# A change to a kernel

A Trainium2 kernel in Tile for eight cores. Each change is traced through the code before it is run; then its result is given, and at the end why.

## The inputs

From the reference program:

~~~python
kernel_name = 'mk_seq_postln_d1_jaxref_r2_a62a91'
~~~

The reference program's inputs, by name, type and shape, before any split over the cores:

~~~text
L0_attn_x: bfloat16 [4, 2048, 512]
L0_attn_fwd_log_real: bfloat16 [128]
L0_attn_fwd_imag: bfloat16 [128]
L0_attn_fwd_B_real: bfloat16 [128, 512]
L0_attn_fwd_B_imag: bfloat16 [128, 512]
L0_attn_fwd_C_real: bfloat16 [512, 128]
L0_attn_fwd_C_imag: bfloat16 [512, 128]
L0_attn_fwd_D: bfloat16 [512]
L0_attn_fwd_log_Delta: bfloat16 [128]
L0_attn_bwd_log_real: bfloat16 [128]
L0_attn_bwd_imag: bfloat16 [128]
L0_attn_bwd_B_real: bfloat16 [128, 512]
L0_attn_bwd_B_imag: bfloat16 [128, 512]
L0_attn_bwd_C_real: bfloat16 [512, 128]
L0_attn_bwd_C_imag: bfloat16 [512, 128]
L0_attn_bwd_D: bfloat16 [512]
L0_attn_bwd_log_Delta: bfloat16 [128]
L0_ffn_weight: bfloat16 [512, 512]
~~~

## The kernel

This version passes the check below.

~~~python
import math
from concourse import bass, mybir
from concourse.libnrt import PhysicalAddress, get_dma_mask_from_physical, logical_to_physical_core_id
BF = mybir.dt.bfloat16
F32 = mybir.dt.float32
I32 = mybir.dt.int32
ACTF = mybir.ActivationFunctionType
ALU = mybir.AluOpType
ENG = mybir.EngineType
H = 512
P = 128
ROWS = 1024
M = ROWS // 2
NCH = 8
CP = M // NCH
TWO_PI = 6.2831850
PI = 3.1415925
RND = 12582912.0
def input_shard_spec():
    return {"L0_attn_x": (("core_a", "core_b"), "hbm", None)}
def _popcount(mask):
    return bin(mask).count("1")
def kernel(tc, ins, outs):
    nc = tc.nc
    out = outs[0][:, :, :]
    x = ins["L0_attn_x"][:, :, :]
    V, S, G, T = nc.vector, nc.scalar, nc.gpsimd, nc.tensor
    dirs = ("fwd", "bwd")
    with (
        tc.sbuf_pool(name="const", bufs=1) as cp,
        tc.sbuf_pool(name="work", bufs=3) as wp,
        tc.psum_pool(name="psg", bufs=3) as pg,
        tc.psum_pool(name="psy", bufs=4) as py,
        tc.psum_pool(name="pss", bufs=1) as pss,
    ):
        def const(shape, dt, name):
            return cp.tile(shape, dt, name=name)
        def small(name, n=2):
            return const([P, n], F32, name)
        ms_cm = tc.manual_schedule(engines={ENG.PE, ENG.Activation, ENG.DVE, ENG.Pool, ENG.SP})
        ms_cm.__enter__()
        warm = const([P, H], BF, "warm")
        V.memset(warm[:], 0.0)
        dummy = small("dummy", 1)
        prm = const([P, 3, 3], BF, "prm")
        xr = [const([P, H], BF, f"xr{c}") for c in range(NCH)]
        braw = const([P, 2, 2, H], BF, "braw")
        craw = const([P, 2, 2, 4, P], BF, "craw")
        draw = const([P, 3, 4], BF, "draw")
        wr = const([P, 4, H], BF, "wr")
        col = lambda ap: ap.rearrange("(p o) -> p o", o=1)
        for i, name, eng in ((0, "log_Delta", S), (1, "log_real", nc.sync), (2, "imag", G)):
            for d in range(2):
                eng.dma_start(out=prm[:, i, d:d + 1], in_=col(ins[f"L0_attn_{dirs[d]}_{name}"][:]))
        S.activation(out=dummy[:], in_=warm[:, 0:1], func=ACTF.Exp)
        halfS = nc.sync.partition_id() & 1
        def load_x(c):
            src = halfS * (NCH - 1 - 2 * c) + c
            nc.sync.dma_start(out=xr[c][:], in_=x[0, bass.ds(src * P, P), :])
        for c in range(4):
            load_x(c)
        for d in range(2):
            for i, part in enumerate(("real", "imag")):
                nc.sync.dma_start(out=braw[:, d, i, :], in_=ins[f"L0_attn_{dirs[d]}_B_{part}"][:, :])
        for c in range(4, NCH):
            load_x(c)
        nc.sync.dma_start(out=wr[:], in_=ins["L0_ffn_weight"][:, :].rearrange("(c p) i -> p c i", p=P))
        for d in range(2):
            for i, part in enumerate(("real", "imag")):
                nc.sync.dma_start(
                    out=craw[:, d, i, :, :],
                    in_=ins[f"L0_attn_{dirs[d]}_C_{part}"][:, :].rearrange("(c p) s -> p c s", p=P),
                )
        for d in range(2):
            with nc.allow_non_contiguous_dma(reason="512 values, one per partition and column"):
                nc.sync.dma_start(out=draw[:, d, :], in_=ins[f"L0_attn_{dirs[d]}_D"][:].rearrange("(c p) -> p c", p=P))
        ident = const([P, 2, P], BF, "ident")
        G.memset(ident[:], 1.0)
        G.affine_select(out=ident[:, 0, :], in_=ident[:, 0, :], pattern=[[-1, P]], compare_op=ALU.is_equal,
                        fill=0.0, base=0, channel_multiplier=1)
        G.affine_select(out=ident[:, 1, :], in_=ident[:, 1, :], pattern=[[1, P]], compare_op=ALU.is_equal,
                        fill=0.0, base=-(P - 1), channel_multiplier=1)
        eye = ident[:, 0, :]
        neye = const([P, P], BF, "neye")
        G.tensor_scalar(out=neye[:], in0=eye, scalar1=-1.0, scalar2=None, op0=ALU.mult)
        tI = const([P, 2, M + 1], F32, "tI")
        G.iota(tI[:, 0, :], pattern=[[2, M + 1]], base=0, channel_multiplier=0, allow_small_or_imprecise_dtypes=True)
        G.iota(tI[:, 1, :], pattern=[[-2, M + 1]], base=2 * M, channel_multiplier=0, allow_small_or_imprecise_dtypes=True)
        ones_f = const([P, P], F32, "ones_f")
        V.memset(ones_f[:], 1.0)
        ones_b = const([P, 1], BF, "ones_b")
        V.memset(ones_b[:], 1.0 / H)
        pi_c = const([P, 1], F32, "pi_c")
        V.memset(pi_c[:], PI / 2)
        mhalf = const([P, 1], F32, "mhalf")
        V.memset(mhalf[:], -0.5)
        jneg = const([P, P], BF, "jneg")
        V.memset(jneg[:], -1.0 / H)
        halfV = V.partition_id() & 1
        halfT = T.partition_id() & 1
        halfG = G.partition_id() & 1
        wps = pss.tile([P, H], F32, tag="s", name="wps")
        for _ in range(7):
            T.matmul(wps[:], lhsT=warm[:, 0:P], rhs=warm[:], start=True, stop=True)
        flip = const([P, P], BF, "flip")
        V.tensor_copy(out=flip[:], in_=ident[:, bass.ds(halfV, 1), :].rearrange("p o c -> p (o c)"))
        sel = const([P, 3, 2], F32, "sel")
        for i in range(3):
            V.tensor_copy(out=prm[:, i, 2:3], in_=prm[:, i, 0:1])
            V.tensor_copy(out=sel[:, i, :], in_=prm[:, i, bass.ds(halfV, 2)])
        im = sel[:, 2, :]
        da = const([P, 2, 2], F32, "da")
        dl, a = da[:, 0, :], da[:, 1, :]
        S.activation(out=dl, in_=sel[:, 0, :], func=ACTF.Exp)
        S.activation(out=a, in_=sel[:, 1, :], func=ACTF.Exp)
        f, f0, f1 = small("f"), small("f0"), small("f1")
        adl, r, r2 = small("adl"), small("r"), small("r2")
        phs, tr = small("phs", 2), small("tr", 4)
        mag, q1, q2, tiny = small("mag"), small("q1"), small("q2"), small("tiny")
        sre, sim, den, rden, q3 = small("sre"), small("sim"), small("den"), small("rden"), small("q3")
        V.tensor_tensor(out=adl[:], in0=a, in1=dl, op=ALU.mult)
        V.scalar_tensor_tensor(out=f[:], in0=im, scalar=1.0 / (2 * math.pi), in1=dl, op0=ALU.mult, op1=ALU.mult)
        V.tensor_tensor(out=mag[:], in0=a, in1=a, op=ALU.mult)
        S.activation(out=r[:], in_=adl[:], func=ACTF.Exp, scale=-1.0)
        V.tensor_scalar(out=f1[:], in0=f[:], scalar1=RND, scalar2=RND, op0=ALU.add, op1=ALU.subtract)
        V.tensor_tensor(out=q1[:], in0=im, in1=im, op=ALU.mult)
        V.tensor_tensor(out=f0[:], in0=f[:], in1=f1[:], op=ALU.subtract)
        S.activation(out=tr[:, 0:2], in_=f0[:], func=ACTF.Sin, scale=TWO_PI)
        ph = const([P, 2, 2, M + 1], F32, "ph")
        tab = const([P, 2, 3, M + 1], BF, "tab")
        def phases(d):
            G.tensor_scalar(out=ph[:, d, 0, :], in0=tI[:, d, :], scalar1=f0[:, d:d + 1], scalar2=0.0, op0=ALU.mult, op1=ALU.add)
            G.tensor_scalar(out=ph[:, d, 1, :], in0=ph[:, d, 0, :], scalar1=1.0, scalar2=RND, op0=ALU.mult, op1=ALU.add)
            G.tensor_scalar(out=ph[:, d, 1, :], in0=ph[:, d, 1, :], scalar1=-RND, scalar2=1.0, op0=ALU.add, op1=ALU.mult)
            G.tensor_tensor(out=ph[:, d, 0, :], in0=ph[:, d, 0, :], in1=ph[:, d, 1, :], op=ALU.subtract)
        phases(0)
        V.tensor_tensor(out=mag[:], in0=mag[:], in1=q1[:], op=ALU.add)
        V.scalar_tensor_tensor(out=phs[:], in0=f0[:], scalar=-1.0, in1=f0[:], op0=ALU.mult, op1=ALU.max)
        S.activation(out=tr[:, 2:4], in_=phs[:], func=ACTF.Sin, scale=-TWO_PI, bias=pi_c[:])
        V.tensor_scalar(out=tiny[:], in0=mag[:], scalar1=1e-12, scalar2=None, op0=ALU.is_lt)
        V.tensor_tensor(out=r2[:], in0=r[:], in1=r[:], op=ALU.mult)
        V.scalar_tensor_tensor(out=q1[:], in0=a, scalar=1e-6, in1=tiny[:], op0=ALU.add, op1=ALU.mult)
        V.tensor_tensor(out=q2[:], in0=im, in1=tiny[:], op=ALU.mult)
        V.tensor_tensor(out=sre[:], in0=q1[:], in1=a, op=ALU.subtract)
        V.tensor_tensor(out=sim[:], in0=q2[:], in1=im, op=ALU.subtract)
        V.tensor_tensor(out=den[:], in0=sre[:], in1=sre[:], op=ALU.mult)
        V.tensor_tensor(out=q3[:], in0=sim[:], in1=sim[:], op=ALU.mult)
        V.tensor_tensor(out=den[:], in0=den[:], in1=q3[:], op=ALU.add)
        V.reciprocal(out=rden[:], in_=den[:])
        V.tensor_tensor(out=sre[:], in0=sre[:], in1=rden[:], op=ALU.mult)
        V.tensor_tensor(out=sim[:], in0=sim[:], in1=rden[:], op=ALU.mult)
        lre, lim = small("lre"), small("lim")
        cf = const([P, 2, 2], F32, "cf")
        u1, u2, u3, u4 = small("u1"), small("u2"), small("u3"), small("u4")
        V.tensor_tensor(out=lre[:], in0=r[:], in1=tr[:, 2:4], op=ALU.mult)
        V.tensor_tensor(out=lim[:], in0=r[:], in1=tr[:, 0:2], op=ALU.mult)
        V.scalar_tensor_tensor(out=u1[:], in0=lre[:], scalar=-1.0, in1=sre[:], op0=ALU.add, op1=ALU.mult)
        V.scalar_tensor_tensor(out=u3[:], in0=lre[:], scalar=-1.0, in1=sim[:], op0=ALU.add, op1=ALU.mult)
        V.tensor_tensor(out=u2[:], in0=lim[:], in1=sim[:], op=ALU.mult)
        V.tensor_tensor(out=u4[:], in0=lim[:], in1=sre[:], op=ALU.mult)
        V.tensor_tensor(out=cf[:, 0, :], in0=u1[:], in1=u2[:], op=ALU.subtract)
        V.tensor_tensor(out=cf[:, 1, :], in0=u3[:], in1=u4[:], op=ALU.add)
        rb = [const([P, 2, 2, P], BF, f"rb{d}") for d in range(2)]
        def diags(d, e):
            for (i, j, c) in ((0, 0, 0), (0, 1, 1), (1, 0, 1), (1, 1, 0)):
                e.tensor_scalar(out=rb[d][:, i, j, :], in0=neye[:] if (i, j) == (1, 0) else eye, scalar1=cf[:, c, d:d + 1],
                                scalar2=1.0, op0=ALU.mult, op1=ALU.mult)
        diags(0, V)
        xT = const([P, 2, 4, ROWS // 2], BF, "xT")
        xT2 = xT[:].rearrange("p h k (m two) -> p h k two m", two=2)
        def transpose_x(i, e):
            pt = py.tile([P, 4, 2, P], BF, tag="y", name="pt")
            for s_ in range(2):
                for k in range(4):
                    T.transpose(pt[:, k, s_, :], xr[2 * i + s_][:, k * P:(k + 1) * P], flip[:])
            e(out=xT[:, i // 2, :, (i % 2) * 256:(i % 2 + 1) * 256], in_=pt[:].rearrange("p k s c -> p k (s c)"))
        WB = [const([P, 4, 2, P], BF, f"WB{d}") for d in range(2)]
        def weights_b(d, e0, e1):
            slot = halfT if d == 0 else 1 - halfT
            for kk, e in ((0, e0), (2, e1)):
                pb = pg.tile([P, 2, 2, P], F32, tag="g", name="pb")
                for k in (kk, kk + 1):
                    for i in range(2):
                        T.matmul(pb[:, k - kk, :, :].rearrange("p a b -> p (a b)"),
                                 lhsT=braw[:, bass.ds(slot, 1), i, k * P:(k + 1) * P].rearrange("p o c -> p (o c)"),
                                 rhs=rb[d][:, i, :, :].rearrange("p a b -> p (a b)"), start=(i == 0), stop=(i == 1))
                (S.copy if e is S else V.tensor_copy)(out=WB[d][:, kk:kk + 2, :, :], in_=pb[:])
        z = const([P, 2, 2, M + 1], BF, "z")
        HM = M // 2
        zin = const([P, 2, 2, M], BF, "zin")
        vv = const([P, 2, 2, M], BF, "vv")
        def xh(k, par, lo, n):
            h, lo = lo // HM, lo % HM
            return xT2[:, h, k, par, lo:lo + n]
        def project_skipped(d, lo, n):
            ms = slice(lo, lo + n)
            pv = py.tile([P, 2, n], F32, tag="y", name="pv")
            for c in range(2):
                for k in range(4):
                    T.matmul(pv[:, c, :], lhsT=WB[d][:, k, 1 - c, :], rhs=xh(k, d, lo, n), start=(k == 0), stop=(k == 3))
            S.copy(out=vv[:, d, :, ms], in_=pv[:])
        def project(d, lo, n):
            ms = slice(lo, lo + n)
            pu = py.tile([P, 2, n], F32, tag="y", name="pu")
            for c in range(2):
                for k in range(4):
                    T.matmul(pu[:, c, :], lhsT=WB[d][:, k, c, :], rhs=xh(k, 1 - d, lo, n), start=(k == 0), stop=False)
                T.matmul(pu[:, c, :], lhsT=dL[d][:, 0, :], rhs=vv[:, d, 1 - c, ms], start=False, stop=False)
                T.matmul(pu[:, c, :], lhsT=dL[d][:, 2 - c, :], rhs=vv[:, d, c, ms], start=False, stop=True)
            uv = const([P, 2, n], BF, f"uv{d}_{lo}")
            S.copy(out=uv[:], in_=pu[:])
            return uv
        def rotate(d, lo, n, uv, e1=V, e2=V):
            off = lo + (1 if d == 0 else 0)
            ts_ = slice(off, off + n)
            t1 = wp.tile([P, 2, n], BF, tag="t1", name="t1")
            t2 = wp.tile([P, 2, n], BF, tag="t2", name="t2")
            e1.tensor_tensor(out=t1[:], in0=tab[:, d, 1:3, ts_], in1=uv[:, 0:1, :].to_broadcast([P, 2, n]), op=ALU.mult)
            e2.tensor_tensor(out=t2[:], in0=tab[:, d, 0:2, ts_], in1=uv[:, 1:2, :].to_broadcast([P, 2, n]), op=ALU.mult)
            V.tensor_tensor(out=zin[:, d, :, lo:lo + n], in0=t1[:], in1=t2[:], op=ALU.add)
        def table_abs(d, e):
            if e is S:
                S.activation(out=ph[:, d, 1, :], in_=ph[:, d, 0, :], func=ACTF.Abs)
            else:
                V.scalar_tensor_tensor(out=ph[:, d, 1, :], in0=ph[:, d, 0, :], scalar=-1.0, in1=ph[:, d, 0, :], op0=ALU.mult, op1=ALU.max)
        def table_cos(d):
            S.activation(out=tab[:, d, 1, :], in_=ph[:, d, 1, :], func=ACTF.Sin, scale=-TWO_PI, bias=pi_c[:])
        def table_sin(d):
            S.activation(out=tab[:, d, 0, :], in_=ph[:, d, 0, :], func=ACTF.Sin, scale=TWO_PI)
        def table_nsin(d):
            (V if d == 0 else G).tensor_scalar(out=tab[:, d, 2, :], in0=tab[:, d, 0, :], scalar1=-1.0, scalar2=1.0, op0=ALU.mult, op1=ALU.mult)
        CT = [const([P, 2, H], BF, f"CT{d}") for d in range(2)]
        dL = [const([P, 3, P], BF, f"dL{d}") for d in range(2)]
        dD = [const([P, 4, P], BF, f"dD{d}") for d in range(2)]
        drf = const([P, 2, 4], F32, "drf")
        def diag_d(d):
            for k in range(4):
                G.tensor_scalar(out=dD[d][:, k, :], in0=eye, scalar1=drf[:, d, k:k + 1], scalar2=1.0, op0=ALU.mult, op1=ALU.mult)
        def diag_l(d):
            for j_, (c, src) in enumerate(((lre, eye), (lim, eye), (lim, neye[:]))):
                G.tensor_scalar(out=dL[d][:, j_, :], in0=src, scalar1=c[:, d:d + 1], scalar2=1.0, op0=ALU.mult, op1=ALU.mult)
        diag_l(0)
        transpose_x(0, S.copy)
        transpose_x(1, S.copy)
        halfA = S.partition_id() & 1
        for _ in range(3):
            T.matmul(wps[:], lhsT=warm[:, 0:P], rhs=warm[:], start=True, stop=True)
        weights_b(0, V, S)
        table_sin(0)
        phases(1)
        transpose_x(2, V.tensor_copy)
        transpose_x(3, V.tensor_copy)
        table_abs(0, V)
        project_skipped(0, 0, HM)
        table_cos(0)
        table_nsin(0)
        project_skipped(0, HM, HM)
        asum = small("asum", 1)
        wv = wr[:].rearrange("p a b -> p (a b)")
        V.tensor_reduce(out=asum[:], in_=wv, op=ALU.add, axis=mybir.AxisListType.X, apply_absolute_value=True)
        uvA0 = project(0, 0, HM)
        diags(1, G)
        wsum = small("wsum", 1)
        wsc, nwsc, thr, nthr = small("wsc", 1), small("nwsc", 1), small("thr", 1), small("nthr", 1)
        table_sin(1)
        uvA1 = project(0, HM, HM)
        pa_ = pss.tile([P, 1], F32, tag="s", name="pa_")
        T.matmul(pa_[:], lhsT=ones_f[:], rhs=asum[:], start=True, stop=True)
        S.copy(out=wsum[:], in_=pa_[:])
        diag_l(1)
        def scan_a(hh):
            for c in range(2):
                V.tensor_tensor_scan(out=z[:, 0, c, 1 + hh * HM:1 + (hh + 1) * HM], data0=r2[:, 0:1].to_broadcast([P, HM]),
                                     data1=zin[:, 0, c, hh * HM:(hh + 1) * HM],
                                     initial=0.0 if hh == 0 else z[:, 0, c, HM:HM + 1], op0=ALU.mult, op1=ALU.add)
        QM = M // 4
        tn = const([P, 4, H], BF, "tn")
        tp = const([P, 4, H], BF, "tp")
        M2 = const([P, 4, H], BF, "M2")
        mrow = const([P, H], BF, "mrow")
        cmean = small("cmean", 4)
        def output_weights(d):
            slot = halfT if d == 0 else 1 - halfT
            pool, tag = ((pg, "g"), (py, "y"))[d]
            pc = pool.tile([P, 2, H], BF, tag=tag, name="pc")
            for i in range(2):
                for k in range(4):
                    T.transpose(pc[:, i, k * P:(k + 1) * P],
                                craw[:, bass.ds(slot, 1), i, k, :].rearrange("p o c -> p (o c)"), eye)
            return pc
        def output_weights_out(d, pc):
            S.copy(out=CT[d][:, 0, :], in_=pc[:, 0, :])
            S.activation(out=CT[d][:, 1, :], in_=pc[:, 1, :], func=ACTF.Copy, scale=-1.0)
        rotate(0, 0, HM, uvA0)
        scan_a(0)
        weights_b(1, S, S)
        pc0 = output_weights(0)
        table_abs(1, S)
        table_cos(1)
        project_skipped(1, HM, HM)
        pc1 = output_weights(1)
        uvq = {}
        uvq[3] = project(1, 3 * QM, QM)
        S.activation(out=dummy[:], in_=warm[:, 0:1], func=ACTF.Gelu)
        output_weights_out(0, pc0)
        project_skipped(1, 0, HM)
        uvq[2] = project(1, 2 * QM, QM)
        output_weights_out(1, pc1)
        rotate(0, HM, HM, uvA1, V, G)
        scan_a(1)
        G.tensor_scalar(out=wsc[:], in0=wsum[:], scalar1=1.0 / (H * H), scalar2=1e-5, op0=ALU.mult, op1=ALU.max)
        G.tensor_scalar(out=thr[:], in0=wsc[:], scalar1=0.5, scalar2=1.0, op0=ALU.mult, op1=ALU.mult)
        G.tensor_scalar(out=nthr[:], in0=wsc[:], scalar1=-0.5, scalar2=1.0, op0=ALU.mult, op1=ALU.mult)
        G.tensor_scalar(out=nwsc[:], in0=wsc[:], scalar1=-1.0, scalar2=1.0, op0=ALU.mult, op1=ALU.mult)
        G.tensor_copy(out=draw[:, 2, :], in_=draw[:, 0, :])
        G.tensor_copy(out=drf[:], in_=draw[:, bass.ds(halfG, 2), :])
        diag_d(0)
        table_nsin(1)
        cs = const([P, 2], BF, "cs")
        cr = const([P, 2], BF, "cr")
        e1, e2 = small("e1"), small("e2")
        V.tensor_tensor(out=e1[:], in0=tab[:, 0, 0:2, M], in1=z[:, 0, 0, M:M + 1].to_broadcast([P, 2]), op=ALU.mult)
        V.tensor_tensor(out=e2[:], in0=tab[:, 0, 1:3, M], in1=z[:, 0, 1, M:M + 1].to_broadcast([P, 2]), op=ALU.mult)
        V.tensor_tensor(out=cs[:], in0=e1[:], in1=e2[:], op=ALU.add)
        recv = [const([P, 7, H], BF, f"recv{c}") for c in range(NCH)]
        mine = [const([P, H], BF, f"mine{c}") for c in range(NCH)]
        cc_cm = tc.collective(replica_groups=[list(range(8))], shared_outs=[cr[:]] + [t[:] for t in recv], sems=NCH + 1)
        cc = cc_cm.__enter__()
        def place(arm):
            rank = arm.logical % 8
            base = arm.logical - rank
            return rank, base
        for arm in tc.SwitchCoreId([ENG.Pool], n=128):
            rank, base = place(arm)
            peer = logical_to_physical_core_id(base + (rank ^ 1), arm.node_id_4, trn_type="TRN2")
            mask = get_dma_mask_from_physical(int(arm) % 128, peer)
            pa = PhysicalAddress.from_phys(peer, node_id=arm.node_id_4)
            cc.remote_dma(cr[:], cs[:], remote_sem=cc.sems[NCH], pid=pa.pnc, routing_id=pa.rid, dma_engine_mask=mask)
            cc.wait_inc(cc.sems[NCH], _popcount(mask), acquire=[cr[:]])
        V.tensor_scalar(out=tp[:], in0=wr[:], scalar1=thr[:], scalar2=wsc[:], op0=ALU.is_gt, op1=ALU.mult)
        V.tensor_scalar(out=tn[:], in0=wr[:], scalar1=nthr[:], scalar2=nwsc[:], op0=ALU.is_lt, op1=ALU.mult)
        rotate(1, 3 * QM, QM, uvq[3], G, V)
        diag_d(1)
        pn = pss.tile([P, 4], F32, tag="s", name="pn")
        for i in range(4):
            for n, t_ in enumerate((tp, tn)):
                for o in range(4):
                    T.matmul(pn[:, i:i + 1], lhsT=t_[:, o, i * P:(i + 1) * P], rhs=ones_b[:], start=(n == 0 and o == 0), stop=(n == 1 and o == 3))
        def ffn_block(i):
            pm = pg.tile([P, 4, P], F32, tag="g", name="pm")
            for o in range(4):
                for n, t_ in enumerate((tp, tn)):
                    T.matmul(pm[:, o, :], lhsT=t_[:, o, i * P:(i + 1) * P], rhs=eye, start=(n == 0), stop=(n == 1 and o != i))
                if o == i:
                    T.matmul(pm[:, o, :], lhsT=eye, rhs=eye, start=False, stop=True)
            src = pm[:].rearrange("p a b -> p (a b)")
            if i in (0, 3):
                V.tensor_scalar(out=M2[:, i, :], in0=src, scalar1=cmean[:, i:i + 1], scalar2=None, op0=ALU.add)
            else:
                S.activation(out=M2[:, i, :], in_=src, func=ACTF.Identity, bias=cmean[:, i:i + 1])
        def center_rows():
            pr = pg.tile([P, H], F32, tag="g", name="pr")
            for i in range(4):
                T.matmul(pr[:], lhsT=jneg[:], rhs=M2[:, i, :], start=(i == 0), stop=(i == 3))
            S.copy(out=mrow[:], in_=pr[:])
        def center_apply(i):
            V.tensor_tensor(out=M2[:, i, :], in0=M2[:, i, :], in1=mrow[:], op=ALU.add)
        G.memset(z[:, 0, :, 0:1], 0.0)
        V.tensor_copy(out=z[:, 1, ::-1, M], in_=cr[:])
        XO = CP + 2
        W1 = CP + 1
        xc, g0, s1, st2, pq, ps, sm, px = {}, {}, {}, {}, {}, {}, {}, {}
        def states(i):
            lo, hi = i * CP, (i + 1) * CP
            xc[i] = wp.tile([P, 2, 2, 2 * CP + 6], BF, tag="xc", name="xc", bufs=4)
            t3 = wp.tile([P, 2, 2, W1], BF, tag="t3", name="t3")
            t4 = wp.tile([P, 2, 2, W1], BF, tag="t4", name="t4")
            js = slice(lo, hi + 1)
            def scan(c):
                init = cr[:, 1 - c:2 - c] if i == NCH - 1 else z[:, 1, c, hi:hi + 1]
                V.tensor_tensor_scan(out=z[:, 1, c, lo:hi][:, ::-1], data0=r2[:, 1:2].to_broadcast([P, CP]),
                                     data1=zin[:, 1, c, lo:hi][:, ::-1], initial=init, op0=ALU.mult, op1=ALU.add)
            return [
                lambda: scan(0),
                lambda: scan(1),
                lambda: V.tensor_tensor(out=t3[:], in0=tab[:, :, 0:2, js], in1=z[:, :, 0:1, js].to_broadcast([P, 2, 2, W1]), op=ALU.mult),
                lambda: V.tensor_tensor(out=t4[:], in0=tab[:, :, 1:3, js], in1=z[:, :, 1:2, js].to_broadcast([P, 2, 2, W1]), op=ALU.mult),
                lambda: V.tensor_tensor(out=xc[i][:, :, :, XO:XO + W1], in0=t3[:], in1=t4[:], op=ALU.add),
            ]
        def half_steps(i):
            ms = slice(i * CP, (i + 1) * CP)
            px[i] = pg.tile([P, 2, 2, CP], F32, tag="g", name="px")
            for d in range(2):
                prev = XO + (0 if d == 0 else 1)
                for c in range(2):
                    o = px[i][:, d, c, :]
                    T.matmul(o, lhsT=dL[d][:, 0, :], rhs=xc[i][:, d, c, prev:prev + CP], start=True, stop=False)
                    T.matmul(o, lhsT=dL[d][:, 1 + c, :], rhs=xc[i][:, d, 1 - c, prev:prev + CP], start=False, stop=True)
        def half_steps_out(i):
            V.tensor_tensor(out=xc[i][:, :, :, 0:CP], in0=px[i][:], in1=vv[:, :, :, i * CP:(i + 1) * CP], op=ALU.add)
        yps = {}
        def outputs(i, d, hcs=range(4)):
            ms = slice(i * CP, (i + 1) * CP)
            own = XO + (1 if d == 0 else 0)
            if hcs[0] == 0:
                yps[d] = py.tile([P, 4, P], F32, tag="y", name="yp")
            yv = yps[d][:].rearrange("p k (m two) -> p k two m", two=2)
            for hc in hcs:
                hs = slice(hc * P, (hc + 1) * P)
                T.matmul(yv[:, hc, :, :], lhsT=dD[d][:, hc, :], rhs=xT2[:, i // 4, hc, :, (i % 4) * CP:(i % 4 + 1) * CP], start=True, stop=False)
                for j in range(2):
                    mv_ = xc[i][:, d, 1 - j, 0:2 * own].rearrange("p (two c) -> p two c", two=2)[:, :, 0:CP]
                    if d == 1:
                        mv_ = mv_[:, ::-1, :]
                    T.matmul(yv[:, hc, :, :], lhsT=CT[d][:, j, hs], rhs=mv_, start=False, stop=(j == 1))
            if hcs[-1] == 3:
                gt = wp.tile([P, 4, P], BF, tag=f"g{d}", name="gt")
                S.activation(out=gt[:], in_=yps[d][:], func=ACTF.Gelu)
                g0[i, d] = gt
        def sum_a(i):
            s1[i] = wp.tile([P, 4, P], BF, tag="s1", name="s1")
            (G if i != order[-1] else V).tensor_tensor(out=s1[i][:], in0=g0[i, 0][:], in1=xT[:, i // 4, :, (i % 4) * P:(i % 4 + 1) * P], op=ALU.add)
        def sum_b(i):
            st2[i] = wp.tile([P, 2, 4, P], BF, tag="st2", name="st2")
            V.tensor_tensor(out=st2[i][:, 0, :, :], in0=s1[i][:], in1=g0[i, 1][:], op=ALU.add)
            V.tensor_tensor(out=st2[i][:, 1, :, ::-1], in0=s1[i][:], in1=g0[i, 1][:], op=ALU.add)
        def squares(i):
            sq = wp.tile([P, 4, P], BF, tag="sq", name="sq")
            v = st2[i][:, bass.ds(halfA, 1), :, :].rearrange("p o k c -> p (o k) c")
            S.activation(out=sq[:], in_=v, func=ACTF.Square)
            return sq
        stk = lambda i, k: st2[i][:, bass.ds(halfT, 1), k, :].rearrange("p o c -> p (o c)")
        def ffn(i):
            pq[i] = pg.tile([P, H], F32, tag="g", name="pq")
            for k in range(4):
                T.matmul(pq[i][:], lhsT=stk(i, k), rhs=M2[:, k, :], start=(k == 0), stop=(k == 3))
            sm[i] = wp.tile([P, 8], F32, tag="sm", name="sm")
            qs = wp.tile([P, H], BF, tag="qs", name="qs")
            S.activation(out=qs[:], in_=pq[i][:], func=ACTF.Square, scale=1.0 / math.sqrt(H), accum_out=sm[i][:, 6:7])
        def sums(i, sq):
            ps[i] = pss.tile([P, 2], F32, tag="s", name="ps")
            for k in range(4):
                T.matmul(ps[i][:, 0:1], lhsT=stk(i, k), rhs=ones_b[:], start=(k == 0), stop=(k == 3))
            for k in range(4):
                T.matmul(ps[i][:, 1:2], lhsT=sq[:, k, :], rhs=ones_b[:], start=(k == 0), stop=(k == 3))
        def norm(i):
            c_ = lambda j: sm[i][:, j:j + 1]
            mean, msq = ps[i][:, 0:1], ps[i][:, 1:2]
            return [
                lambda: V.tensor_copy(out=c_(0), in_=mean),
                lambda: V.scalar_tensor_tensor(out=c_(2), in0=mean, scalar=-1.0, in1=c_(0), op0=ALU.mult, op1=ALU.mult),
                lambda: V.tensor_scalar(out=c_(3), in0=msq, scalar1=c_(2), scalar2=1e-5, op0=ALU.add, op1=ALU.add),
                lambda: V.scalar_tensor_tensor(out=c_(3), in0=c_(3), scalar=1e-5, in1=c_(6), op0=ALU.mult, op1=ALU.add),
                lambda: G.tensor_tensor(out=c_(4), in0=c_(3), in1=mhalf[:], op=ALU.pow),
            ]
        def run(*lists):
            for k in range(max((len(l) for l in lists), default=0)):
                for l in lists:
                    if k < len(l):
                        l[k]()
        def finish(i):
            S.activation(out=mine[i][:], in_=pq[i][:], func=ACTF.Copy, scale=sm[i][:, 4:5])
        ov = out.flatten().rearrange("(r c p f) -> c p r f", r=8, c=NCH, p=P)
        def gather(c):
            for arm in tc.SwitchCoreId([ENG.Pool, ENG.SP], n=128):
                rank, base = place(arm)
                phys = lambda r_: logical_to_physical_core_id(base + r_, arm.node_id_4, trn_type="TRN2")
                root = phys(0)
                if rank == 0:
                    tot = sum(_popcount(get_dma_mask_from_physical(phys(r_), root)) for r_ in range(1, 8))
                    cc.wait_inc(cc.sems[c], tot, acquire=[recv[c][:]])
                    nc.sync.dma_start(out=ov[c][:, 0, :], in_=mine[c][:])
                    nc.sync.dma_start(out=ov[c][:, 2::2, :], in_=recv[c][:, 1::2, :])
                    nc.sync.dma_start(out=ov[NCH - 1 - c][:, 1::2, :], in_=recv[c][:, 0::2, :])
                else:
                    mask = get_dma_mask_from_physical(int(arm) % 128, root)
                    pa = PhysicalAddress.from_phys(root, node_id=arm.node_id_4)
                    cc.remote_dma(recv[c][:, rank - 1, :], mine[c][:], remote_sem=cc.sems[c],
                                  pid=pa.pnc, routing_id=pa.rid, dma_engine_mask=mask)
        order = list(reversed(range(NCH)))
        b7 = states(order[0])
        run(b7[:2])
        V.tensor_scalar(out=cmean[:], in0=pn[:], scalar1=-1.0, scalar2=-1.0 / H, op0=ALU.mult, op1=ALU.add)
        run(b7[2:])
        ffn_block(0)
        ffn_block(1)
        half_steps(order[0])
        half_steps_out(order[0])
        outputs(order[0], 0)
        ffn_block(2)
        sum_a(order[0])
        run(states(order[1]))
        rotate(1, 2 * QM, QM, uvq[2])
        run(states(order[2]))
        ffn_block(3)
        outputs(order[0], 1)
        half_steps(order[1])
        half_steps_out(order[1])
        center_rows()
        sum_b(order[0])
        for i in range(4):
            center_apply(i)
        sq = {}
        st4, st3 = states(order[3]), states(order[4])
        for n in range(1, NCH + 1):
            i = order[n] if n < NCH else None
            nxt = order[n + 1] if n + 1 < NCH else None
            ahead = order[n + 2] if n + 2 < NCH else None
            prv = order[n - 1]
            fin = order[n - 2] if n > 2 else None
            if n == 1:
                outputs(i, 0)
                uvq[1] = project(1, QM, QM)
                rotate(1, QM, QM, uvq[1])
                sq[prv] = squares(prv)
                ffn(prv)
                sums(prv, sq[prv])
                half_steps(nxt)
                run(st4[:2])
                sum_a(i)
                half_steps_out(nxt)
                outputs(i, 1)
                run(norm(prv))
                finish(prv)
                gather(prv)
            elif n == 2:
                sum_b(prv)
                run(st4[2:])
                outputs(i, 0)
                sq[prv] = squares(prv)
                outputs(i, 1, [0, 1])
                uvq[0] = project(1, 0, QM)
                run(st3[:2])
                ffn(prv)
                half_steps(nxt)
                sums(prv, sq[prv])
                outputs(i, 1, [2, 3])
                sum_a(i)
                half_steps_out(nxt)
                run(norm(prv))
                run(st3[2:])
                finish(prv)
                gather(prv)
            elif n < NCH - 1:
                if n > 3:
                    run(norm(fin))
                sum_b(prv)
                outputs(i, 0)
                if n > 3:
                    half_steps(nxt)
                outputs(i, 1, [0, 1])
                if n == 3:
                    half_steps(nxt)
                sq[prv] = squares(prv)
                if n > 3:
                    finish(fin)
                ffn(prv)
                sums(prv, sq[prv])
                outputs(i, 1, [2, 3])
                half_steps_out(nxt)
                sum_a(i)
                if n == 3:
                    rotate(1, 0, QM, uvq[0])
                if ahead is not None:
                    run(states(ahead))
                if n > 3:
                    gather(fin)
            elif n == NCH - 1:
                run(norm(fin))
                sum_b(prv)
                outputs(i, 0)
                sq[prv] = squares(prv)
                outputs(i, 1)
                sum_a(i)
                ffn(prv)
                finish(fin)
                sums(prv, sq[prv])
                sum_b(i)
                gather(fin)
            else:
                sq[prv] = squares(prv)
                ffn(prv)
                sums(prv, sq[prv])
                run(norm(fin))
                finish(fin)
                run(norm(prv))
                finish(prv)
                gather(fin)
                gather(prv)
        cc_cm.__exit__(None, None, None)
        ms_cm.__exit__(None, None, None)
~~~

## The check

Each version is built for the chip and then run in the instruction-level simulator with its race detector on. The run must end, and the outputs must be finite and agree with the reference within bounds. A version can fail by a data race, a semaphore race, a deadlock, NaN or inf, wrong values, a read of memory that it has not written, or a refusal by the build. The simulator fills memory that was never written with NaN and refuses most reads of bytes that still belong to an earlier tile. Tile gives a tile its slot at its first write; tiles of one tag take their slots in the order in which the code first writes them, while other ready work may be reordered; a deadlock over slots is found when the kernel is built.

## Change 1, to the kernel above

~~~diff
--- before.py
+++ after.py
@@ -447,8 +447,7 @@
             c_ = lambda j: sm[i][:, j:j + 1]
             mean, msq = ps[i][:, 0:1], ps[i][:, 1:2]
             return [
-                lambda: V.tensor_copy(out=c_(0), in_=mean),
-                lambda: V.scalar_tensor_tensor(out=c_(2), in0=mean, scalar=-1.0, in1=c_(0), op0=ALU.mult, op1=ALU.mult),
+                lambda: V.scalar_tensor_tensor(out=c_(2), in0=mean, scalar=-1.0, in1=mean, op0=ALU.mult, op1=ALU.mult),
                 lambda: V.tensor_scalar(out=c_(3), in0=msq, scalar1=c_(2), scalar2=1e-5, op0=ALU.add, op1=ALU.add),
                 lambda: V.scalar_tensor_tensor(out=c_(3), in0=c_(3), scalar=1e-5, in1=c_(6), op0=ALU.mult, op1=ALU.add),
                 lambda: G.tensor_tensor(out=c_(4), in0=c_(3), in1=mhalf[:], op=ALU.pow),
@@ -538,42 +537,39 @@
                 sum_a(i)
                 half_steps_out(nxt)
                 run(norm(prv))
-                run(st3[2:])
-                finish(prv)
-                gather(prv)
             elif n < NCH - 1:
                 if n > 3:
                     run(norm(fin))
                 sum_b(prv)
+                if n == 3:
+                    run(st3[2:])
                 outputs(i, 0)
                 if n > 3:
                     half_steps(nxt)
-                outputs(i, 1, [0, 1])
+                outputs(i, 1, [0, 1, 2])
+                finish(fin)
+                sq[prv] = squares(prv)
+                ffn(prv)
+                sums(prv, sq[prv])
                 if n == 3:
                     half_steps(nxt)
-                sq[prv] = squares(prv)
-                if n > 3:
-                    finish(fin)
-                ffn(prv)
-                sums(prv, sq[prv])
-                outputs(i, 1, [2, 3])
+                outputs(i, 1, [3])
                 half_steps_out(nxt)
                 sum_a(i)
                 if n == 3:
                     rotate(1, 0, QM, uvq[0])
                 if ahead is not None:
                     run(states(ahead))
-                if n > 3:
-                    gather(fin)
+                gather(fin)
             elif n == NCH - 1:
                 run(norm(fin))
                 sum_b(prv)
                 outputs(i, 0)
-                sq[prv] = squares(prv)
+                finish(fin)
                 outputs(i, 1)
                 sum_a(i)
+                sq[prv] = squares(prv)
                 ffn(prv)
-                finish(fin)
                 sums(prv, sq[prv])
                 sum_b(i)
                 gather(fin)
~~~

### Trace

1. The diff, hunk by hunk.
   - `norm`: drops `V.tensor_copy(out=c_(0), in_=mean)`; the product for `c_(2)` now takes `in0=mean` and `in1=mean`, both slices of `ps[i]` (PSUM, tag "s", one slot).
   - n == 2: drops `run(st3[2:])`, `finish(prv)` and `gather(prv)`.
   - 2 < n < 7: `run(st3[2:])` enters at n == 3; `finish(fin)` and `gather(fin)` lose their n > 3 guard; `outputs(i, 1, …)` is split [0,1,2] and [3]; `finish`, `squares`, `ffn` and `sums` shift, and half_steps at n == 3 follows them. Tags "g", "s", "xc", "t3", "t4", "sm", "sq", "qs" and `cc.sems[c]` are touched.
   - n == 7: `finish(fin)` moves up, and `squares(prv)` moves behind `sum_a(i)`.

2. Does every chunk still get norm, finish and gather once, in order? `order` = 7,6,5,4,3,2,1,0. At n=1, chunk 7 is handled. At n=2, `run(norm(prv))` serves chunk 6. At n=3, fin = order[1] = 6 (set because n > 2), so finish and gather of 6 happen there, and `if n > 3` keeps norm(6) from running twice. At n=4, fin = 5: norm, finish, gather. At n=7, fin = 2. At n=8, fin = 1 and prv = 0. All eight are covered once, and `cc.sems[c]` keeps one wait per chunk. All cores run the same sequence 7,6,5,…, so the root's waits meet the same sends as before.

3. Is `xc[3]` written before its use, now that `st3[2:]` is later? st3 = states(order[4]) is chunk 3. `run(st3[:2])` scans z columns 192..255 at n=2; `run(st3[2:])` at n=3 reads z 192..256 and writes xc[3]. The first reader is `half_steps(nxt)` at n=3, with nxt = order[4] = 3, which now stands below `outputs(i, 1, [0, 1, 2])`. The writer precedes it in code. outputs at n=3 uses i = 4, whose xc came from st4 at n=2. The order is writer first.

4. Could "xc" (4 slots), "t3" or "t4" (3 slots) be written in a bad order? First writes go 7,6,5,4,3,2,…. xc[3] is the fifth and takes the slot of xc[7], whose last reader is `outputs(order[0], 1)`, before the loop. xc[2], written by `run(states(ahead))` at n=3, takes the slot of xc[6], last read at n=2 in `outputs(i, 1, [2, 3])`. t3 and t4 are consumed inside their own list. No slot is awaited from a later reader.

5. Does holding pq[6] longer overfill "g" with its 3 slots? At n=2, pq[6] is written by `ffn(prv)`, then px[4] by half_steps, and px[4] is freed by `half_steps_out(nxt)`. At n=3, finish(6) reads pq[6]; ffn(5) takes a slot; half_steps(3) takes another: at most pq[6], pq[5], px[3], which is three. At n=4, px[2] comes first (live pq[5], px[2]), then finish(5), then pq[4]: three again. n=5 and n=6 repeat this. At n=7 no half_steps exists: pq[2], pq[1]. At n=8: pq[1], pq[0]. The number never exceeds 3.

6. Can the engine order cycle? At n=3 ScalarE runs gelu(4,0), finish(6), squares(5), the ffn square of 5, gelu(4,1). finish(6) needs `c_(4)` from GpSimd, which needs norm(6) from n=2: nothing later. TensorE's ffn(5) needs st2[5] from `sum_b(prv)`, which needs gelus of n=2. half_steps(3) needs xc[3], written by VectorE ahead of anything that awaits it. `half_steps_out(nxt)` waits for TensorE, whose earlier items need only ScalarE's squares. No edge points forwards.

7. At n=7: ScalarE does gelu(0,0), finish(2), gelu(0,1), squares(1), ffn square. finish(2) needs norm(2), run first in that trip. sum_a(0) on VectorE needs gelu(0,0); sum_b(0) needs gelu(0,1). ffn(1) reads st2[1] already made. sums(1) takes slot "s" after norm(2) has read ps[2]; at n=3, sums(5) follows norm(6) from n=2. Both are ordered by the one-slot release.

8. Does the [0,1,2]/[3] split break the accumulation in `yp`? hcs[0] == 0 allocates in the first call; hcs[-1] == 3 gives the Gelu in the second. The tile is 4·128·4 = 2048 bytes, one bank, and each hc closes its three matmuls before the next start. ffn, sums and px use other tiles, hence other banks. The split changes no value.

9. Small buffers. sm[5] is written after finish(6) in code; "sm", "sq", "qs" and "st2" have three slots, with two live at most. `c_(0)` now has no writer; its only reader was the removed operand. `c_(2)`, `c_(3)`, `c_(4)` and `c_(6)` each have a writer before a read.

10. Are the new operands legal? `mean = ps[i][:, 0:1]` is a [128,1] PSUM slice. The new line is `scalar_tensor_tensor(out=c_(2), in0=mean, scalar=-1.0, in1=mean, …)`: both tensor inputs are in PSUM, and the scalar is an immediate, so no pointer-scalar exception applies. The Trainium skill's PSUM page says a VectorE instruction may take at most one tensor input from PSUM, and that given two the chip reads the second as zeros without an error. Every other two-input VectorE line in the kernel keeps at most one in PSUM: `half_steps_out` pairs px with SBUF vv, and the removed copy into `c_(0)` existed to feed in1 from SBUF. So this is an instruction that the hardware rule does not allow.

11. What would follow if it ran? With zero for in1, `c_(2)` = 0 and `c_(3)` = msq + 1e-5 instead of msq − mean² + 1e-5. The next line multiplies that by 1e-5 and adds `c_(6)`, the mean square of the centred ffn output. The error is 1e-5·mean² beside `c_(6)`, too small to move the output visibly unless `c_(6)` is itself near that size. All terms stay positive, so no NaN arises from `pow`. Wrong values are therefore unlikely; the fault shows only if the operand rule is enforced.

12. Weighing: the reordering holds in slots, engine order and semaphores. The one suspect is the double PSUM input, in every call of `norm`. It breaks a stated operand rule on every schedule, and a refusal at build would come before any run. Whether a check enforces it is not printed; if none does, the numbers would most likely still agree. The forecast is a build refusal, with a pass as the sizeable alternative.

Verdict before the run: the build refuses it (chance of passing: 40 in 100).

### Result

The version was refused by the build.

~~~text
ValueError: I-1090: both tensor inputs of this Vector instruction are in PSUM, and the engine takes the second as zeros. Copy one of them to SBUF first
I-1090 was traced at kernel.py:540
~~~

## Trying a fix

Step 10 found this fault. I-1090 is its double PSUM operand: in0=mean and in1=mean in the line of norm that writes c_(2), both slices of ps[i]. The removed copy into c_(0) returns, which supplies one SBUF operand; the reordering stays. No other Vector line printed takes two PSUM tensors.

~~~diff
--- before.py
+++ after.py
@@ -448,5 +448,6 @@
             mean, msq = ps[i][:, 0:1], ps[i][:, 1:2]
             return [
-                lambda: V.scalar_tensor_tensor(out=c_(2), in0=mean, scalar=-1.0, in1=mean, op0=ALU.mult, op1=ALU.mult),
+                lambda: V.tensor_copy(out=c_(0), in_=mean),
+                lambda: V.scalar_tensor_tensor(out=c_(2), in0=mean, scalar=-1.0, in1=c_(0), op0=ALU.mult, op1=ALU.mult),
                 lambda: V.tensor_scalar(out=c_(3), in0=msq, scalar1=c_(2), scalar2=1e-5, op0=ALU.add, op1=ALU.add),
                 lambda: V.scalar_tensor_tensor(out=c_(3), in0=c_(3), scalar=1e-5, in1=c_(6), op0=ALU.mult, op1=ALU.add),
~~~

With in1=c_(0) in SBUF, the product has one PSUM input, and the copy is written before it on the same engine. The sm tile has 8 columns, so no space is added. The remaining risk is a fault in the reordering that the refusal hid: the g slots reach three of three at n == 3, and ScalarE and TensorE orders changed. Recounting finds no cycle, so a pass is likely. Chance of passing: 88 in 100.

The patched version passed the check.

The pass confirms that the double PSUM input was the fault and that the reordering left no second one that the check sees; the patched version was not run on a chip. The patch cures the fault: `in1=c_(0)` is a real SBUF operand. It gives up the change's removal of one VectorE copy in each `norm` and keeps the rest. The reordered hunks were tested only together. The attempt's count of three "g" slots at n == 3 is too high: px[3] is written after `sums(5)`, which waits for the ScalarE squares placed behind `finish(6)`, so pq[6] is already read and two are live. Three can be held at n == 4, as pq[5], px[2] and pq[4], which still fits.

## Why change 1 failed

The deciding rule comes from the Trainium skill's PSUM page: a VectorE instruction may take at most one tensor input from PSUM, and the second is read as zeros with no error. Pointer scalars do not count, but the `scalar=-1.0` here is an immediate. Before the change, `V.tensor_copy(out=c_(0), in_=mean)` protected the line by putting the value in SBUF.

On a chip. The build refuses this version, so no program exists and nothing reaches a chip.

The trace in hindsight. Step 10 decided it.

Step 4 is false in "xc[6], last read at n=2 in `outputs(i, 1, [2, 3])`": at n=2 i is `order[2]` = 5, so that call reads xc[5]; xc[6] is last read at n=1 by `outputs(i, 1)`. The slot is still free for xc[2].

Step 6 is false in "whose earlier items need only ScalarE's squares": ffn(5) also needs st2[5] from VectorE's `sum_b`, and sums(5) needs the "s" slot after norm(6) has read it. Both stand earlier in code.

The refusal settles the doubt about enforcement in step 12. The value estimate of step 11 was never run. The reordering stands in the patched version, which passed.

To carry over. When an edit removes a PSUM-to-SBUF copy and feeds the PSUM slice straight into a VectorE instruction, count its tensor inputs from PSUM: one is allowed, and a [P, 1] pointer scalar does not count.
